# A change to a kernel

A Trainium2 kernel in raw Bass. Each change is traced through the code before it is run; then its result is given, and at the end why.

## The inputs

From the reference program:

~~~python
kernel_name = 'mk_audio_tower_d1_tok_audfeat256_r4_8ae835'
~~~

The reference program's inputs, by name, type and shape:

~~~text
x: float32 [64, 64, 256]
L0_tok_w: float32 [1, 64]
L0_tok_b: float32 [1]
L0_attn_wq: float32 [1024, 64]
L0_attn_wkv: float32 [128, 64]
L0_attn_wo: float32 [64, 1024]
L0_attn_q_norm_w: float32 [64]
L0_attn_k_norm_w: float32 [64]
L0_ffn_router_w: float32 [8, 64]
L0_ffn_w1: float32 [8, 64, 64]
L0_ffn_b1: float32 [8, 64]
L0_ffn_w2: float32 [8, 64, 64]
L0_ffn_b2: float32 [8, 64]
~~~

## The kernel

This version passes the check below. Parts that the changes do not touch are left out, as marked.

~~~python
from contextlib import ExitStack
import numpy as np
import concourse.bass as bass
from concourse import mybir
F32 = mybir.dt.float32
F32R = mybir.dt.float32r
I32 = mybir.dt.int32
ALU = mybir.AluOpType
ACT = mybir.ActivationFunctionType
AX = mybir.AxisListType.X
B, F, TIME, K = 64, 64, 256, 8
W = TIME // K
D = F
H = 16
E = 8
P = 128
NPAIR = H // 2
HALVES = 2
RB = B // HALVES
NT = RB * W // P
TOK = NT * P
NJ = B // 2 // HALVES
EPS_LN = 1e-5
EPS_RMS = 1.1920929e-07
# ... lines 25 to 30 stand in the diff
    [0, P, D, D, W, 32, (E // 2) * P, NPAIR * 32, E]).tolist()
def shape_constants():
    c = np.zeros((P, C_END), np.float32)
# ... lines 34 to 36 left out
    theta = np.arange(W, dtype=np.float32)[:, None] * freqs[None, :].astype(np.float32)
    cos, sin = np.cos(theta).astype(np.float32), np.sin(theta).astype(np.float32)
    c[:, C_COS:C_SIN] = np.repeat(cos, 2, axis=1)[p % W]
    c[:, C_SIN:C_MASK] = (np.repeat(sin, 2, axis=1) * np.tile([-1.0, 1.0], D // 2))[p % W]
    c[:, C_MASK:C_ROW] = np.where(np.arange(W)[None, :] <= (p % W)[:, None], 0.0, NEG)
    q = np.arange(32)
    c[:, C_ROW:C_SELC] = (p[:, None] % 64) == (32 * (q // 16) + q % 16)[None, :]
    for pr in range(E // 2):
# ... lines 45 to 48 left out
        for h2 in range(2):
# ... lines 50 to 52 left out
    for h2 in range(2):
# ... lines 54 to 58 left out
def pe_order():
    jobs = []
    def add(region, *key):
        jobs.append((key, region))
    turn = [0]
    def add01(*key):
        add("P%d" % (turn[0] % 2), *key)
        turn[0] += 1
    def attention(hf, extra, between={}):
        for T in range(NT + 4):
            if T < NT:
                add01("S", hf, T)
            if 3 <= T < NT + 3:
# ... lines 72 to 78 stand in the diff
    def one(region, *key):
        return lambda: add(region, *key)
    add("B5", "score", 0)
    add("P2", "wb", 0, 0)
    add("P0", "wb", 0, 1)
    add("B4", "hT", 0)
    add("P2", "wb", 0, 2)
    add("B5", "xT", 0)
    add("P2", "wb", 0, 3)
    turn[0] = 1
    add01("A", 0, 0, 0)
# ... lines 90 to 96 left out
    add("B4", "kv", 1)
    add("B5", "score", 1)
    add01("A", 0, 1, 2)
    add01("A", 0, 1, 3)
    for k in range(8):
        add01("D", 0, k)
        if k == 0:
            add("B5", "ss", 0)
        if k in (1, 3, 5, 7):
            add("P2", "wb", 1, k // 2)
        if k == 4:
# ... lines 108 to 115 stand in the diff
    for q in range(4):
        add01("A", 1, 1, q)
        if q == 0:
            add("B4", "yT", 1)
    add("P2", "KT", 1)
    for k in range(8):
        add01("D", 1, k)
        if k == 0:
            add("B5", "ss", 1)
        if k == 4:
            add("B4", "ssT", 1)
# ... lines 127 to 155 stand in the diff
def audio_tower(nc, x, tok_w_t, tok_b, wq_t, wkv_t, wo_t, q_norm_w, k_norm_w, router_t, w1_t, b1_t, w2, b2,
                const, rot, out):
    jobs = pe_order()
    region_of, use_of, uses = {}, {}, {}
    for key, region in jobs:
        uses[region] = uses.get(region, 0) + 1
        region_of[key], use_of[key] = region, uses[region]
    with ExitStack() as ctx:
        def sb(name, shape, dt=F32):
            return ctx.enter_context(nc.sbuf_tensor(name, shape, dt))
        def sem(name):
            return ctx.enter_context(nc.semaphore(name))
        ps = {r: ctx.enter_context(nc.psum_tensor("ps_" + r, [P, 1024], F32)) for r in ("P0", "P1", "P2")}
        ps |= {r: ctx.enter_context(nc.psum_tensor("ps_" + r, [P, 512], F32)) for r in ("B4", "B5")}
        filled = {r: sem("filled_" + r) for r in ps}
        freed = {r: sem("freed_" + r) for r in ps}
        qr_sb = sb("qr_sb", [P, RB, NPAIR, W])
        raw = qr_sb[:, :, :, :].rearrange("p b a t -> p (b a t)")
        wq_raw, wkv_raw, w1_raw, router_raw = (raw[:, a:b] for a, b in ((0, 1024), (1024, 1152), (1152, 1664), (1664, 1672)))
# ... lines 175 to 180 left out
        norm_w = sb("norm_w", [P, 2, D])
        key_gain = sb("key_gain", [P, D])
        tokb_sb = sb("tokb_sb", [P, 1])
        wz = sb("wz", [P, 64])
        wqT = sb("wqT", [P, 2, H * D], F32R)
        wkvT = sb("wkvT", [P, 2, P], F32R)
        routerT = sb("routerT", [P, 2, E], F32R)
        w1s = sb("w1s", [P, 2, E * D], F32R)
# ... lines 189 to 196 left out
        prod = sb("prod", [P, 2, 4 * TIME])
        pooledT = sb("pooledT", [P, NJ * W])
        after_x = x_sb[:, :, :].rearrange("p j t -> p (j t)")
        value_block = after_x[:, 0:RB * P].rearrange("p (b m) -> p b m", b=RB)
# ... lines 201 to 213 left out
        kv_sb = sb("kv_sb", [P, NT, P])
# ... lines 215 to 223 left out
        xs2 = xs
        rt = sb("rt", [P, 8, NT, E])
        r1 = sb("r1", [P, 6, NT])
# ... lines 227 to 236 stand in the diff
        block = ctx.enter_context(nc.Block())
        def wait_filled(eng, *key):
            r = region_of[key]
            eng.wait_ge(filled[r], use_of[key])
            return ps[r]
        def is_freed(*key):
            return freed[region_of[key]]
        def wait_freed(eng, *key):
            eng.wait_ge(freed[region_of[key]], use_of[key])
        def rotated(k):
            return qr_sb[:, :, :, 4 * k:4 * k + 4].rearrange("p b a t -> p t a b")
        def square_slot_free(eng, hf, p):
            if p >= SQ_RING:
                eng.wait_ge(S["squares_used"], (NPAIR - 1) * hf + p - SQ_RING + 1)
            elif hf:
                wait_filled(eng, "PT", 0, NT - 1)
# ... lines 253 to 268 stand in the diff
            sp.dma_start(woT[:, :, :], wo_t.rearrange("p (a m) -> p a m", a=NPAIR)).then_inc(s_wo, 16)
            sp.wait_ge(S["zeroed"], 1)
            sp.dma_start(b2_sb[0:E, :], b2).then_inc(s_wff, 16)
            sp.dma_start(b2_sb[E:2 * E, :], b2).then_inc(s_wff, 16)
            ov = out.rearrange("(J j c) w f -> c j w J f", c=2, j=4)
            n = 0
            for s, (t0, nt) in enumerate(SEG):
                wait_freed(sp, "zT", s)
                r = h2_sb[:, t0:t0 + nt, :].rearrange("p (J c) f -> p c J f", c=2)
                for c in range(2):
                    for j4 in range(4):
                        sp.dma_start(ov[c, j4, :, t0 // 2:(t0 + nt) // 2, :],
                                     r[32 * j4:32 * j4 + 32, c, :, :]).then_inc(s_out, 16)
                        n += 16
            sp.wait_ge(s_out, n)
        @block.gpsimd
        def _(pool):
            def rows(n):
                return prob[:, n % PROB_RING, :, :, :, :].rearrange("p g j h s -> p (g j h) s")
            def scale(hf, T):
# ... lines 289 to 292 left out
                nc.gpsimd.tensor_tensor(rows(n), rows(n), r.unsqueeze(2).to_broadcast([P, 16, W]),
                                        ALU.mult).then_inc(S["logits_ready"], 1)
            def normalise(hf, T):
                n = NT * hf + T
                pool.wait_ge(S["prob_sums"], n + 1)
                nc.gpsimd.tensor_tensor(rows(n), rows(n), row_stat[:, n % PROB_RING, 2, :].unsqueeze(2).to_broadcast([P, 16, W]),
                                        ALU.mult).then_inc(S["prob_ready"], 1)
            nc.gpsimd.memset(wz[:, :], 0.0).then_inc(S["wz_zero"], 1)
            nc.gpsimd.memset(b2_sb[:, :], 0.0).then_inc(S["zeroed"], 1)
            def squares(hf, p):
                wait_freed(pool, "A", hf, 0, p // 2)
                square_slot_free(pool, hf, p)
                nc.gpsimd.tensor_tensor(sq_sb[:, p % SQ_RING, 0:512], q_sb[:, p, 0:512], q_sb[:, p, 0:512],
                                        ALU.mult).then_inc(S["q_squared_p"], 1)
            steps = [0]
            def link(ins):
                steps[0] += 1
                ins.then_inc(S["pool_link"], 1)
                pool.wait_ge(S["pool_link"], steps[0])
            def rope(hf):
                wait_freed(pool, "kv", 2 * hf)
                wait_freed(pool, "kv", 2 * hf + 1)
                mul = nc.gpsimd.tensor_tensor
                k, b = kv_sb[:, :, 0:D], key_tmp[:, :, :]
                cos, sin = (cst[:, o:o + D].unsqueeze(1).to_broadcast([P, NT, D]) for o in (C_COS, C_SIN))
                kp, bp, sp_ = (a.rearrange("p n (i c) -> p n i c", c=2) for a in (k, b, sin))
                for c in range(2):
                    link(mul(bp[:, :, :, c], kp[:, :, :, 1 - c], sp_[:, :, :, c], ALU.mult))
# ... lines 321 to 335 stand in the diff
                    for p in range(NPAIR):
                        squares(hf, p)
                for T in range(NT + 1):
                    if T < NT:
                        scale(hf, T)
                    if T >= 1:
# ... lines 342 to 351 stand in the diff
                act.dma_start(wq_raw[r, :], wq_t).then_inc(s_wq, 16)
                act.dma_start(wkv_raw[r, :], wkv_t).then_inc(s_wsm, 16)
                act.dma_start(router_raw[r, :], router_t).then_inc(s_wsm, 16)
            act.dma_start(norm_w[:, 0, :], q_norm_w.rearrange("(a d) -> a d", a=1).to_broadcast([P, D])).then_inc(s_wsm, 16)
            act.dma_start(norm_w[:, 1, :], k_norm_w.rearrange("(a d) -> a d", a=1).to_broadcast([P, D])).then_inc(s_wsm, 16)
            def copy(o, i):
# ... lines 358 to 363 stand in the diff
                nc.scalar.activation(pool_w[r, :], score_sb[r, :], ACT.Exp).then_inc(S["pool_exp"], 1)
            def h_out(q):
                t = wait_filled(act, "hT", q)
                copy(h_sb[:, 4 * q:4 * q + 4, :], t[:, 0:256].rearrange("p (n f) -> p n f", f=D)).then_inc(is_freed("hT", q), 1)
            def xs_hi(q):
                t = wait_filled(act, "xT", q)
                if q >= 2:
                    wait_filled(act, "A", 0, 1, 3)
                    wait_filled(act, "kv", 1)
                copy(xs[:, 512 * (q % 2):512 * (q % 2) + 512], t[:, :]).then_inc(S["xs_hi"], 1)
# ... lines 374 to 380 stand in the diff
                t = wait_filled(act, "KT", hf)
                act.wait_ge(S["zeroed"], 3)
                if hf:
                    wait_filled(act, "S", 0, NT - 1)
                for h2 in range(2):
                    r = slice(64 * h2, 64 * h2 + 64)
                    i = copy(key_block[r, 0:RB, W * h2:W * h2 + W], t[r, :].rearrange("p (b s) -> p b s", s=W))
                i.then_inc(is_freed("KT", hf), 1)
            def q_out(hf, c, q):
                t = wait_filled(act, "A", hf, c, q)
                if hf and q == 0:
                    wait_filled(act, "OP", c)
                copy(q_sb[:, 2 * q:2 * q + 2, 512 * c:512 * c + 512], t[:, :].rearrange("p (a n) -> p a n", a=2))\
                    .then_inc(is_freed("A", hf, c, q), 1)
            def q_square(hf, p):
                wait_freed(act, "A", hf, 1, p // 2)
                square_slot_free(act, hf, p)
                nc.scalar.activation(sq_sb[:, p % SQ_RING, 512:1024], q_sb[:, p, 512:1024],
                                     ACT.Square).then_inc(S["q_squared"], 1)
            def qr_out(hf, k):
                t = wait_filled(act, "D", hf, k)
# ... lines 402 to 410 stand in the diff
                    wait_filled(act, "PV", 0, NT - 1)
# ... lines 412 to 421 stand in the diff
                act.wait_ge(S["logits_ready"], n + 1)
                e = prob[:, n % PROB_RING, :, :, :, :].rearrange("p g j h s -> p (g j h s)")
                nc.scalar.activation(e, e, ACT.Exp).then_inc(S["prob_exp"], 1)
            def attended_out(hf, T):
                t = wait_filled(act, "PV", hf, T)
                if T == 0:
                    wait_filled(act, "D", hf, 7)
                copy(o_sb[:, :, P * T:P * T + P].rearrange("p a (j t) -> p j a t", j=4),
                     t[:, :].rearrange("p (j a t) -> p j a t", j=4, a=NPAIR)).then_inc(is_freed("PV", hf, T), 1)
# ... lines 431 to 434 left out
            def attn(hf, extra):
                for T in range(NT + 4):
                    if 3 <= T < NT + 3:
                        probT_out(hf, T - 3)
                    if T >= 4:
                        attended_out(hf, T - 4)
                    if T < NT:
                        exp_out(hf, T)
                    for f in extra.get(T, []):
                        f()
            def y_out(q):
                t = wait_filled(act, "OP", q)
                if q == 2:
                    wait_filled(act, "zT", 0)
                o = 256 * (q % 2)
                copy(y_sb[:, o:o + 256], t[:, 0:256]).then_inc(is_freed("OP", q), 1)
            def xs2_hi(s):
                t0, nt = SEG[s]
                t = wait_filled(act, "x2T", s)
                if s == 0:
                    wait_filled(act, "A", 1, 1, 3)
                    wait_filled(act, "kv", 3)
                elif s == 1:
                    wait_filled(act, "L1", 0, 3)
                    wait_filled(act, "lg", 0)
                copy(xs2[:, P * (t0 % NT):P * (t0 % NT + nt)], t[:, 0:P * nt]).then_inc(S["xs2_hi"], 1)
            def gate_exp(s):
                nt = SEG[s][1]
                wait_freed(act, "lg", s)
                nc.scalar.activation(rt[:, 0, 0:nt, :], rt[:, 0, 0:nt, :], ACT.Exp).then_inc(S["gate_exp"], 1)
            def gateT_out(s):
                t0, nt = SEG[s]
                t = wait_filled(act, "cT", s)
                if s:
                    wait_filled(act, "L2", 0)
                act.wait_ge(S["zeroed"], 4)
                copy(gateT[0:2 * E, P * (t0 % NT):P * (t0 % NT + nt)], t[0:2 * E, 0:P * nt]).then_inc(is_freed("cT", s), 1)
# ... lines 472 to 478 stand in the diff
                    n = 8 // nt
                    for a in range(n):
                        pr = n * i + a
                        ins = nc.scalar.activation(hid[:, pr, P * (t0 % NT):P * (t0 % NT + nt)],
                                                   t[:, P * nt * a:P * nt * (a + 1)], ACT.Gelu, bias=b1_sb[:, pr:pr + 1])
                    ins.then_inc(is_freed("L1", s, i), 1)
            def z_out(s):
                n = 64 * SEG[s][1]
                o = 256 * (s == 2)
                t = wait_filled(act, "L2", s)
# ... lines 489 to 504 stand in the diff
            q_out(0, 0, 0)
            h_out(1)
            for q in range(1, 4):
                q_out(0, 0, q)
            xs_hi(1)
            q_out(0, 1, 0)
            q_out(0, 1, 1)
            kv_out(0)
            kv_out(1)
# ... lines 514 to 547 stand in the diff
            xs2_hi(2)
            gate_exp(2)
            gelu(2)
            z_out(1)
            gateT_out(2)
            z_out(2)
        @block.vector
        def _(dve):
            chain = [0]
            def link(ins):
                chain[0] += 1
                ins.then_inc(S["dve_link"], 1)
                dve.wait_ge(S["dve_link"], chain[0])
            tt, ts, red, stt = (nc.vector.tensor_tensor, nc.vector.tensor_scalar, nc.vector.tensor_reduce,
# ... lines 562 to 564 left out
            def rsqrt(y, v, t):
                link(ts(t.bitcast(I32), v.bitcast(I32), 1, None, ALU.logical_shift_right))
                link(ts(y.bitcast(I32), t.bitcast(I32), -1.0, float(RSQRT_MAGIC), ALU.mult, ALU.add))
                for step in range(3):
                    link(tt(t, y, y, ALU.mult))
                    link(stt(out=t, in0=t, scalar=-0.5, in1=v, op0=ALU.mult, op1=ALU.mult))
                    last = stt(out=y, in0=t, scalar=1.5, in1=y, op0=ALU.add, op1=ALU.mult)
                    if step < 2:
                        link(last)
                return last
            dve.wait_ge(s_cst, 16)
# ... lines 576 to 595 stand in the diff
                sc, pw = score_sb[r, :], pool_w[r, :]
                mx, sm, inv = (win_stat[r, i, :] for i in range(3))
                dve.wait_ge(s_tokw, 48)
                ts(sc, t[r, 0:TIME], tokb_sb[r, :], None, ALU.add).then_inc(is_freed("score", hf), 1)
                wait_freed(dve, "score", hf)
                v = sc.rearrange("p (w k) -> p w k", k=K)
                link(red(mx, v, AX, ALU.max))
                tt(v, v, bc(mx, K), ALU.subtract).then_inc(S["score_shift"], 1)
                dve.wait_ge(S["pool_exp"], hf + 1)
                v = pw.rearrange("p (w k) -> p w k", k=K)
                link(red(sm, v, AX, ALU.add))
                link(nc.vector.reciprocal(inv, sm))
                link(tt(v, v, bc(inv, K), ALU.mult))
                other = slice(64 - 64 * hf, 128 - 64 * hf)
                link(nc.vector.tensor_copy(pool_ws[r, hf, :], pw))
                tt(pool_ws[other, hf, :], pw, pool_ws[r, hf, :].bitcast(F32), ALU.subtract)\
                    .then_inc(S["pool_w_ready"], 1)
            def pool_sum(hf, i):
                n = 4 * hf + i
# ... lines 615 to 627 stand in the diff
                link(red(sm, h, AX, ALU.add))
                link(ts(nm, sm, 1.0 / D, None, ALU.mult))
                link(tt(dev, h, bc(nm, D), ALU.subtract))
                link(tt(sqd, dev, dev, ALU.mult))
                link(red(ss, sqd, AX, ALU.add))
                link(ts(v, ss, 1.0 / D, EPS_LN, ALU.mult, ALU.add))
                link(rsqrt(y, v, t))
                d2 = dev.unsqueeze(2).to_broadcast([P, nt, 2, D])
                y2 = y.unsqueeze(2).unsqueeze(3).to_broadcast([P, nt, 2, D])
                return tt(o, d2, y2, ALU.mult)
            def ln1(q, nq):
                for i in range(q, q + nq):
                    wait_freed(dve, "hT", i)
                if q == 2:
                    wait_filled(dve, "xT", 1)
                c = 4 * (q % 2)
                layernorm(ln_sb[:, c:c + 4 * nq, :, :], h_sb[:, 4 * q:4 * (q + nq), :], 4 * nq).then_inc(S["ln_ready"], nq)
            def xs_lo(q):
                t = wait_filled(dve, "xT", q)
                dve.wait_ge(S["xs_hi"], q + 1)
# ... lines 648 to 655 stand in the diff
                link(ts(v, ss, 1.0 / D, EPS_RMS, ALU.mult, ALU.add))
                link(rsqrt(y, v, t))
                a = ktmp[:, 0, :, :]
                link(tt(a, kv_sb[:, :, 0:D], bc(y, D), ALU.mult))
                if hf:
                    wait_filled(dve, "KT", 0)
                g = key_gain[:, :].unsqueeze(1).unsqueeze(1).to_broadcast([P, NT, 2, D])
                tt(kn[:, :, :, :], a.unsqueeze(2).to_broadcast([P, NT, 2, D]), g, ALU.mult)\
# ... lines 664 to 681 left out
            def shift(hf, T):
# ... lines 683 to 690 left out
                tt(e16, sv, m, ALU.add).then_inc(is_freed("S", hf, T), 1)
# ... lines 692 to 695 left out
                tt(e, e, bc(mx, W), ALU.subtract).then_inc(S["scores_shifted"], 1)
# ... lines 697 to 703 left out
            def attn(hf, extra):
                for T in range(NT + 1):
                    if T < NT:
                        shift(hf, T)
                    if T >= 1:
                        sums(hf, T - 1)
                    for f in extra.get(T, []):
                        f()
            def ln2(s):
                t0, nt = SEG[s]
                for q in range(t0 // 4, (t0 + nt) // 4):
                    t = wait_filled(dve, "yT", q)
                    tv = t[:, 0:256].rearrange("p (i c m) -> p c i m", c=2, m=D)
                    h, h2 = (b[:, 4 * q:4 * q + 4, :].rearrange("p (c i) m -> p c i m", c=2) for b in (h_sb, h2_sb))
                    tt(h2, tv, h, ALU.add).then_inc(is_freed("yT", q), 1)
                    wait_freed(dve, "yT", q)
                h2 = h2_sb[:, t0:t0 + nt, :]
                wait_filled(dve, *(("x2T", 0) if s else ("xT", 3)))
                o = ln2_sb[:, t0 % NT:t0 % NT + nt, :, :]
                layernorm(o, h2, nt).then_inc(S["ln2_ready"], 1)
                dve.wait_ge(S["ln2_ready"], s + 1)
                link(tt(h2, h2, o[:, :, 0, :], ALU.add))
            def xs2_lo(s):
                t0, nt = SEG[s]
                t = wait_filled(dve, "x2T", s)
                dve.wait_ge(S["xs2_hi"], s + 1)
                o = xs2[64:128, P * (t0 % NT):P * (t0 % NT + nt)]
                tt(o, t[64:128, 0:P * nt], o.bitcast(F32), ALU.subtract).then_inc(is_freed("x2T", s), 1)
            def router(s):
# ... lines 733 to 737 left out
                tt(rt[:, 0, 0:nt, :], lg, bc(m0, E), ALU.subtract).then_inc(is_freed("lg", s), 1)
            def top2(s):
# ... lines 740 to 743 left out
                dve.wait_ge(S["gate_exp"], s + 1)
# ... lines 745 to 764 left out
                tt(g[:, :, E:2 * E], cc, g[:, :, 0:E].bitcast(F32), ALU.subtract).then_inc(S["gate_ready"], 1)
            def gate_hidden(s, i):
                t0, nt = SEG[s]
                n = 8 // nt
                wait_freed(dve, "L1", s, i)
                t = wait_filled(dve, "cb", s, i)
                h = hid[:, n * i:n * (i + 1), P * (t0 % NT):P * (t0 % NT + nt)]
                tt(h, t[:, :].rearrange("p (a n) -> p a n", a=n), h, ALU.mult).then_inc(is_freed("cb", s, i), 1)
            def finish(s):
                t0, nt = SEG[s]
                t = wait_filled(dve, "zT", s)
                tv = t[:, 0:64 * nt].rearrange("p (i c m) -> p c i m", c=2, m=D)
                r = h2_sb[:, t0:t0 + nt, :].rearrange("p (c i) m -> p c i m", c=2)
# ... lines 778 to 784 stand in the diff
                pool_sum(0, 2)
                xs_lo(0)
# ... lines 787 to 801 stand in the diff
                query_scales(1)
# ... lines 803 to 817 stand in the diff
                for i in range(2):
                    gate_hidden(2, i)
                finish(2)
            blocks()
        @block.tensor
        def _(pe):
# ... lines 824 to 831 left out
            def score(hf):
                pe.wait_ge(s_tokw, 48)
                o = claim("score", hf)
                for g in range(2):
                    pe.wait_ge(s_x[hf][g], 16)
                    for jj in range(8):
                        i = mm(o[64 * hf + 32 * g:64 * hf + 32 * g + 32, 0:TIME], wz[:, 30 - 2 * jj:62 - 2 * jj],
                               x_sb[:, NJ * hf + 8 * g + jj, :], start=jj == 0, stop=jj == 7)
                done(i, "score", hf)
            def wb(hf, q):
                pe.wait_ge(S["selectors"], 1)
                pe.wait_ge(S["pool_w_ready"], hf + 1)
                o = claim("wb", hf, q)
                for j in range(4):
                    jj = 4 * q + j
                    i = mm(o[:, TIME * j:TIME * (j + 1)], row_sel[:, 2 * jj:2 * jj + 2, :].rearrange("p a f -> p (a f)"),
# ... lines 848 to 854 stand in the diff
                    i = turn(o[:, P * j:P * j + P], pooledT[:, c:c + P], ident)
                done(i, "hT", q)
            def xT(q):
                pe.wait_ge(S["ln_ready"], q + 1)
                o = claim("xT", q)
                for T in range(4):
                    i = turn(o[:, P * T:P * T + P], ln_sb[:, 4 * (q % 2) + T, :, :].rearrange("p c d -> p (c d)"), ident)
# ... lines 862 to 868 stand in the diff
                    for part in range(2):
# ... lines 870 to 876 stand in the diff
                    p = 2 * q + a
                    for part in range(2):
                        i = mm(o[:, 512 * a:512 * a + 512], wqT[:, part, P * p:P * p + P], xs[:, 512 * c:512 * c + 512],
# ... lines 880 to 904 left out
            def Dj(hf, k):
                pe.wait_ge(s_rot, 16)
# ... lines 907 to 910 left out
                qv = q_sb[:, :, :].rearrange("p a (b t) -> p a b t", t=W)
                for t in range(4):
# ... lines 913 to 919 stand in the diff
                    wait_freed(pe, "D", hf, 6)
                    wait_freed(pe, "D", hf, 7)
                    wait_freed(pe, "KT", hf)
                o = claim("S", hf, T)
                for g in range(2):
                    for j4 in range(4):
                        b = 4 * T + j4
                        i = mm(o[:, 512 * g + P * j4:512 * g + P * j4 + P],
# ... lines 928 to 938 left out
                                 ident)
                done(i, "PT", hf, T)
# ... lines 941 to 947 stand in the diff
                           probT[:, n % 2, j4 // 2, :, :].rearrange("p g n -> p (g n)"), start=True, stop=True)
                done(i, "PV", hf, T)
            def OP(q):
                wait_freed(pe, "PV", q // 2, 4 * (q % 2) + 3)
                pe.wait_ge(s_wo, 16)
# ... lines 953 to 972 left out
            def lg(s):
# ... lines 974 to 976 left out
                for T in range(nt):
                    c = P * (t0 % NT + T)
                    for part in range(2):
                        i = mm(o[:, E * T:E * T + E], xs2[:, c:c + P], routerT[:, part, :],
                               start=part == 0, stop=part == 1)
                done(i, "lg", s)
            def cT(s):
                t0, nt = SEG[s]
                pe.wait_ge(S["gate_ready"], s + 1)
                o = claim("cT", s)
                for T in range(nt):
                    i = turn(o[0:2 * E, P * T:P * T + P], gate[:, t0 + T, :].bitcast(F32), ident)
                done(i, "cT", s)
# ... lines 990 to 996 stand in the diff
                    for part in range(2):
                        ins = mm(o[:, 512 * c:512 * c + 512], w1s[:, part, P * pr:P * pr + P],
                                 xs2[:, x0:x0 + 512], start=part == 0, stop=part == 1)
                done(ins, "L1", s, i)
            def cb(s, i):
                t0, nt = SEG[s]
                pe.wait_ge(S["selectors"], 2)
                wait_freed(pe, "cT", s)
                o = claim("cb", s, i)
                for c in range(2):
                    pr, x0 = (i, 512 * c) if nt == 8 else (2 * i + c, P * (t0 % NT))
                    ins = mm(o[:, 512 * c:512 * c + 512], expert_sel[:, pr, :], gateT[:, x0:x0 + 512], start=True, stop=True)
# ... lines 1009 to 1015 stand in the diff
                for c in range(2):
                    mm(o[64 * c:64 * c + 64, 0:n], b2_sb[:, :], gateT[:, col[c]:col[c] + n].bitcast(F32),
                       start=True, stop=False)
                for pr in range(4):
                    wait_freed(pe, "cb", s, pr * nt // 8)
                    for c in range(2):
                        i = mm(o[64 * c:64 * c + 64, 0:n], w2_sb[:, pr, :], hid[:, pr, col[c]:col[c] + n],
                               start=False, stop=pr == 3)
                done(i, "L2", s)
            run = {"score": score, "wb": wb, "hT": hT, "xT": xT, "kv": kv, "A": A,
                   "KT": KT, "ss": lambda hf: None, "ssT": ssT, "D": Dj, "S": Sj, "PT": PT, "PV": PV, "OP": OP,
# ... lines 1027 to 1048 left out
~~~

## The check

Each version is built for the chip and then run in the instruction-level simulator with its race detector on. The run must end, and the outputs must be finite and agree with the reference within bounds. A version can fail by a data race, a semaphore race, a deadlock, NaN or inf, wrong values, a read of memory that it has not written, or a refusal by the build. The simulator fills memory that was never written with NaN and refuses most reads of bytes that still belong to an earlier tile.

## Change 1, to the kernel above

~~~diff
--- before.py
+++ after.py
@@ -25,6 +25,7 @@
 NEG = -1e30
 RSQRT_MAGIC = 0x5F3759DF
 SEG = [(0, NT), (NT, NT // 2), (NT + NT // 2, NT // 2)]
+GPSIMD_SUMS = [(2,), (1, 2)]
 SQ_RING = 4
 PROB_RING = 4
 C_ID, C_COS, C_SIN, C_MASK, C_ROW, C_SELC, C_ONES, C_IDX, C_END = np.cumsum(
@@ -72,7 +73,9 @@
                 add("B4", "PT", hf, T - 3)
             for f in between.get(T, []):
                 f()
-            if T >= 4:
+            if T > NT:
+                add01("PV", hf, T - 4)
+            elif T >= 4:
                 add("P2", "PV", hf, T - 4)
             for f in extra.get(T, []):
                 f()
@@ -108,8 +111,8 @@
             add("B4", "ssT", 0)
         if k == 6:
             add("P2", "KT", 0)
-    attention(0, {1: [one("B5", "hT", 2), one("B5", "hT", 3)], 4: [one("B5", "xT", 2), one("B5", "xT", 3)],
-                  5: [one("B5", "kv", 2), one("B5", "kv", 3)],
+    attention(0, {1: [one("B5", "hT", 2), one("B4", "hT", 3)], 4: [one("B5", "xT", 2)], 5: [one("B5", "xT", 3)],
+                  6: [one("B5", "kv", 2)], 7: [one("B5", "kv", 3)],
                   8: [one("B5", "OP", 0)], 9: [lambda: add01("A", 1, 0, 0), lambda: add01("A", 1, 0, 1)],
                   10: [lambda: add01("A", 1, 0, 2)], 11: [lambda: add01("A", 1, 0, 3), one("B4", "yT", 0)]})
     add("B5", "OP", 1)
@@ -127,29 +130,30 @@
             add("P2", "x2T", 0)
         if k == 6:
             add("B5", "lg", 0)
-    for i in range(4):
-        add01("L1", 0, i)
-    add("P2", "cT", 0)
-    attention(1, {**{i: [one("P2", "cb", 0, i)] for i in range(4)},
-                  4: [one("B5", "L2", 0)], 6: [one("B4", "zT", 0)],
+    add01("L1", 0, 0)
+    add01("L1", 0, 1)
+    add("P2", "L1", 0, 2)
+    attention(1, {0: [one("P2", "L1", 0, 3)], 1: [one("P2", "cT", 0), one("P2", "cb", 0, 0)],
+                  2: [one("P2", "cb", 0, 1)], 3: [one("P2", "cb", 0, 2)], 4: [one("P2", "cb", 0, 3)],
+                  5: [one("B5", "L2", 0)], 6: [one("B4", "zT", 0)],
                   7: [one("B5", "OP", 2)], 10: [one("B5", "x2T", 1)], 11: [one("B5", "lg", 1)]},
               {8: [one("B4", "yT", 2)]})
     add("B5", "OP", 3)
+    add("B4", "yT", 3)
     for i in range(2):
         add01("L1", 1, i)
-    add("B4", "yT", 3)
     add("P2", "cT", 1)
-    for i in range(2):
-        add("P2", "cb", 1, i)
+    add("P2", "cb", 1, 0)
     add("B5", "x2T", 2)
+    add("P2", "cb", 1, 1)
     add("B4", "lg", 2)
     for i in range(2):
         add01("L1", 2, i)
     add("B5", "L2", 1)
+    add("P2", "cT", 2)
+    add("P2", "cb", 2, 0)
     add("B4", "zT", 1)
-    add("P2", "cT", 2)
-    for i in range(2):
-        add("P2", "cb", 2, i)
+    add("P2", "cb", 2, 1)
     add("B5", "L2", 2)
     add("B4", "zT", 2)
     return jobs
@@ -227,10 +231,10 @@
         gate = sb("gate", [P, HALVES * NT, 2 * E], F32R)
         hid = rot_sb[:, :, :].rearrange("p t m -> p (t m)").rearrange("p (r n) -> p r n", r=E // 2)
         z_sb = y_sb
-        s_cst, s_rot, s_tokw, s_wq, s_wsm, s_wff, s_wo, s_out = (
-            sem(n) for n in ("cst_in", "rot_in", "tokw_in", "wq_in", "wsmall_in", "wffn_in", "wo_in", "out_stored"))
+        s_cst, s_rot, s_tokw, s_wq, s_wsm, s_w1, s_wff, s_wo, s_out = (
+            sem(n) for n in ("cst_in", "rot_in", "tokw_in", "wq_in", "wsmall_in", "w1_in", "wffn_in", "wo_in", "out_stored"))
         s_x = [[sem(f"x_in{h}{g}") for g in range(2)] for h in range(HALVES)]
-        names = ("wz_zero zeroed weights_hi weights_ready selectors dve_link score_shift pool_exp pool_w_ready pooled "
+        names = ("wz_zero zeroed weights_hi weights_ready selectors dve_link score_shift pool_exp pool_w_ready pooled pooled_p "
                  "ln_ready xs_hi kn_ready values_in q_squared q_squared_p squares_used keys_rotated pool_link scales_moved scores_shifted logits_ready prob_exp "
                  "prob_sums prob_ready ln2_ready xs2_hi gate_exp gate_ready").split()
         S = {n: sem(n) for n in names}
@@ -253,16 +257,12 @@
         @block.sync
         def _(sp):
             xv = x.rearrange("(j c) f t -> (c f) j t", c=2)
-            sp.wait_ge(S["wz_zero"], 1)
-            sp.dma_start(wz[0:64, 30:31], tok_w_t).then_inc(s_tokw, 16)
-            sp.dma_start(wz[64:128, 31:32], tok_w_t).then_inc(s_tokw, 16)
-            sp.dma_start(tokb_sb[:, :], tok_b.rearrange("(a o) -> a o", a=1).to_broadcast([P, 1])).then_inc(s_tokw, 16)
             for hf in range(HALVES):
                 for g in range(2):
                     j = NJ * hf + 8 * g
                     sp.dma_start(x_sb[:, j:j + 8, :], xv[:, j:j + 8, :]).then_inc(s_x[hf][g], 16)
-            sp.dma_start(w1_raw[0:64, :], w1_t).then_inc(s_wff, 16)
-            sp.dma_start(w1_raw[64:128, :], w1_t).then_inc(s_wff, 16)
+            sp.dma_start(w1_raw[0:64, :], w1_t).then_inc(s_w1, 16)
+            sp.dma_start(w1_raw[64:128, :], w1_t).then_inc(s_w1, 16)
             sp.dma_start(rot_sb[:, :, :], rot.rearrange("p (t m) -> p t m", t=W)).then_inc(s_rot, 16)
             sp.dma_start(w2_sb[:, :, :], w2.rearrange("(a e) f m -> (e f) a m", e=2)).then_inc(s_wff, 16)
             sp.dma_start(b1_sb[:, :], b1_t).then_inc(s_wff, 16)
@@ -321,15 +321,37 @@
                 link(mul(k, k, cos, ALU.mult))
                 link(mul(k, k, b, ALU.add))
                 mul(b, k, k, ALU.mult).then_inc(S["keys_rotated"], 1)
+            def lo_part(parts, raw_w):
+                nc.gpsimd.tensor_tensor(parts[:, 1, :], raw_w, parts[:, 0, :].bitcast(F32), ALU.subtract)\
+                    .then_inc(S["weights_ready"], 1)
+            def window_sum(hf, i):
+                n = 4 * hf + i
+                wait_freed(pool, "wb", hf, i)
+                v = prod[:, n % 2, :].rearrange("p (w k) -> p w k", k=K)
+                add_ = nc.gpsimd.tensor_tensor
+                link(add_(v[:, :, 0:4], v[:, :, 0:4], v[:, :, 4:8], ALU.add))
+                link(add_(v[:, :, 0:2], v[:, :, 0:2], v[:, :, 2:4], ALU.add))
+                if hf:
+                    wait_filled(pool, "hT", 1)
+                add_(pooledT[:, 4 * W * i:4 * W * (i + 1)].unsqueeze(2), v[:, :, 0:1], v[:, :, 1:2], ALU.add)\
+                    .then_inc(S["pooled_p"], 1)
+            for n, (parts, raw_w) in enumerate(((wqT, wq_raw), (wkvT, wkv_raw), (routerT, router_raw))):
+                pool.wait_ge(S["weights_hi"], n + 1)
+                lo_part(parts, raw_w)
+            window_sum(0, 2)
+            pool.wait_ge(s_w1, 32)
+            link(nc.gpsimd.tensor_copy(w1s[:, 0, :], w1_raw))
+            lo_part(w1s, w1_raw)
             pool.wait_ge(s_cst, 16)
             for p in range(4):
                 squares(0, p)
+            wait_freed(pool, "wb", 0, 3)
+            nc.gpsimd.memset(value_block[:, :, :], 0.0).then_inc(S["zeroed"], 1)
             rope(0)
-            pool.wait_ge(S["pooled"], 4)
-            nc.gpsimd.memset(value_block[:, :, :], 0.0).then_inc(S["zeroed"], 1)
             for p in range(4, NPAIR):
                 squares(0, p)
-            pool.wait_ge(S["pooled"], 7)
+            window_sum(1, 1)
+            window_sum(1, 2)
             nc.gpsimd.memset(key_block[:, :, :], 0.0).then_inc(S["zeroed"], 1)
             for hf in range(HALVES):
                 if hf:
@@ -342,10 +364,14 @@
                         normalise(hf, T - 1)
                 if hf == 0:
                     rope(1)
-                    pool.wait_ge(S["pooled"], 8)
+                    wait_filled(pool, "wb", 1, 3)
                     nc.gpsimd.memset(gateT[:, :].bitcast(F32), 0.0).then_inc(S["zeroed"], 1)
         @block.scalar
         def _(act):
+            act.wait_ge(S["wz_zero"], 1)
+            act.dma_start(wz[0:64, 30:31], tok_w_t).then_inc(s_tokw, 16)
+            act.dma_start(wz[64:128, 31:32], tok_w_t).then_inc(s_tokw, 16)
+            act.dma_start(tokb_sb[:, :], tok_b.rearrange("(a o) -> a o", a=1).to_broadcast([P, 1])).then_inc(s_tokw, 16)
             act.dma_start(cst[:, :], const).then_inc(s_cst, 16)
             for c in range(2):
                 r = slice(D * c, D * c + D)
@@ -358,6 +384,9 @@
                 return nc.scalar.activation(o, i, ACT.Copy)
             act.wait_ge(s_wq, 32)
             copy(wqT[:, 0, :], wq_raw).then_inc(S["weights_hi"], 1)
+            act.wait_ge(s_wsm, 16 * 6)
+            copy(wkvT[:, 0, :], wkv_raw).then_inc(S["weights_hi"], 1)
+            copy(routerT[:, 0, :], router_raw).then_inc(S["weights_hi"], 1)
             def pool_exp(hf):
                 r = slice(64 * hf, 64 * hf + 64)
                 act.wait_ge(S["score_shift"], hf + 1)
@@ -374,7 +403,7 @@
             def kv_out(q):
                 t = wait_filled(act, "kv", q)
                 if q == 2:
-                    act.wait_ge(S["values_in"], 2)
+                    act.wait_ge(S["values_in"], 4)
                 copy(kv_sb[:, 4 * (q % 2):4 * (q % 2) + 4, :], t[:, 0:512].rearrange("p (n f) -> p n f", f=P))\
                     .then_inc(is_freed("kv", q), 1)
             def keys_in(hf):
@@ -402,9 +431,9 @@
                 if k == 0 and hf:
                     wait_filled(act, "S", 0, NT - 1)
                 elif k == 0:
-                    act.wait_ge(S["weights_ready"], 5)
+                    act.wait_ge(S["weights_ready"], 4)
                 copy(rotated(k), t[:, :].rearrange("p (t a b) -> p t a b", t=4, a=NPAIR)).then_inc(is_freed("D", hf, k), 1)
-            def values_in(hf, half):
+            def values_in(hf, j4):
                 wait_freed(act, "kv", 2 * hf)
                 wait_freed(act, "kv", 2 * hf + 1)
                 if hf:
@@ -412,10 +441,9 @@
                 else:
                     act.wait_ge(S["zeroed"], 2)
                 vb = value_block[:, :, :].rearrange("p (n j) m -> p n j m", j=4)
-                for j4 in (2 * half, 2 * half + 1):
-                    for h2 in range(2):
-                        q = 2 * (j4 % 2) + h2
-                        i = copy(vb[32 * q:32 * q + 32, :, j4, D * h2:D * h2 + D], kv_sb[32 * j4:32 * j4 + 32, :, D:2 * D])
+                for h2 in range(2):
+                    q = 2 * (j4 % 2) + h2
+                    i = copy(vb[32 * q:32 * q + 32, :, j4, D * h2:D * h2 + D], kv_sb[32 * j4:32 * j4 + 32, :, D:2 * D])
                 i.then_inc(S["values_in"], 1)
             def exp_out(hf, T):
                 n = NT * hf + T
@@ -472,7 +500,7 @@
             def gelu(s):
                 t0, nt = SEG[s]
                 if s == 0:
-                    act.wait_ge(s_wff, 96)
+                    act.wait_ge(s_wff, 64)
                 wait_filled(act, *(("L2", 0) if s else ("D", 1, 7)))
                 for i in range(nt // 2):
                     t = wait_filled(act, "L1", s, i)
@@ -489,16 +517,17 @@
                 wait_filled(act, "yT", s + 1)
                 copy(z_sb[:, o:o + n], t[:, 0:n]).then_inc(is_freed("L2", s), 1)
             def squares_and_rotated(hf):
-                for p in range(4):
+                qr_out(hf, 0)
+                for p in range(4, 8):
                     q_square(hf, p)
-                qr_out(hf, 0)
-                q_square(hf, 4)
-                q_square(hf, 5)
-                qr_out(hf, 1)
-                q_square(hf, 6)
-                q_square(hf, 7)
-                qr_out(hf, 2)
-                qr_out(hf, 3)
+                for k in range(1, 4):
+                    qr_out(hf, k)
+            def queries_and_squares(hf, c1):
+                for q in c1:
+                    q_out(hf, 1, q)
+                    if q < 2:
+                        q_square(hf, 2 * q)
+                        q_square(hf, 2 * q + 1)
             pool_exp(0)
             h_out(0)
             xs_hi(0)
@@ -514,34 +543,31 @@
             q_out(0, 1, 2)
             pool_exp(1)
             q_out(0, 1, 3)
+            for p in range(4):
+                q_square(0, p)
             squares_and_rotated(0)
-            values_in(0, 0)
-            qr_out(0, 4)
-            qr_out(0, 5)
-            values_in(0, 1)
-            qr_out(0, 6)
-            qr_out(0, 7)
+            for k in range(4, 8):
+                values_in(0, k - 4)
+                qr_out(0, k)
             keys_in(0)
-            attn(0, {1: [lambda: h_out(2), lambda: h_out(3)], 4: [lambda: xs_hi(2), lambda: xs_hi(3)],
-                     5: [lambda: kv_out(2), lambda: kv_out(3)], 8: [lambda: y_out(0)],
+            attn(0, {1: [lambda: h_out(2), lambda: h_out(3)], 4: [lambda: xs_hi(2)], 5: [lambda: xs_hi(3)],
+                     6: [lambda: kv_out(2)], 7: [lambda: kv_out(3)], 8: [lambda: y_out(0)],
                      9: [lambda: q_out(1, 0, 0), lambda: q_out(1, 0, 1)], 10: [lambda: q_out(1, 0, 2)],
                      11: [lambda: q_out(1, 0, 3)]})
             y_out(1)
-            for q in range(4):
-                q_out(1, 1, q)
+            queries_and_squares(1, range(4))
+            squares_and_rotated(1)
             keys_in(1)
-            squares_and_rotated(1)
             qr_out(1, 4)
             xs2_hi(0)
             qr_out(1, 5)
             values_in(1, 0)
             qr_out(1, 6)
+            values_in(1, 1)
             gate_exp(0)
             qr_out(1, 7)
-            values_in(1, 1)
             gelu(0)
-            gateT_out(0)
-            attn(1, {5: [lambda: z_out(0)], 7: [lambda: y_out(2)], 10: [lambda: xs2_hi(1)], 11: [lambda: gate_exp(1)]})
+            attn(1, {0: [lambda: values_in(1, 2)], 1: [lambda: gateT_out(0), lambda: values_in(1, 3)], 5: [lambda: z_out(0)], 7: [lambda: y_out(2)], 10: [lambda: xs2_hi(1)], 11: [lambda: gate_exp(1)]})
             y_out(3)
             gelu(1)
             gateT_out(1)
@@ -576,20 +602,10 @@
             nc.vector.tensor_copy(row_sel[:, :, :], bc(cst[:, C_ROW:C_SELC], D)).then_inc(S["selectors"], 1)
             nc.vector.tensor_copy(expert_sel[:, :, :], cst[:, C_SELC:C_ONES].rearrange("p (a n) -> p a n", n=P))\
                 .then_inc(S["selectors"], 1)
-            def split(parts, raw_w):
-                link(nc.vector.tensor_copy(parts[:, 0, :], raw_w))
-                return tt(parts[:, 1, :], raw_w, parts[:, 0, :].bitcast(F32), ALU.subtract)
-            def attention_weights():
+            def key_gains():
                 dve.wait_ge(s_wsm, 16 * 6)
-                split(wkvT, wkv_raw).then_inc(S["weights_ready"], 1)
-                split(routerT, router_raw).then_inc(S["weights_ready"], 1)
-                stt(out=key_gain[:, :], in0=norm_w[:, 0, :], scalar=float(D) ** -0.5, in1=norm_w[:, 1, :],
-                    op0=ALU.mult, op1=ALU.mult).then_inc(S["weights_ready"], 1)
-                dve.wait_ge(S["weights_hi"], 1)
-                tt(wqT[:, 1, :], wq_raw, wqT[:, 0, :].bitcast(F32), ALU.subtract).then_inc(S["weights_ready"], 1)
-            def w1_split():
-                dve.wait_ge(s_wff, 96)
-                split(w1s, w1_raw).then_inc(S["weights_ready"], 1)
+                link(stt(out=key_gain[:, :], in0=norm_w[:, 0, :], scalar=float(D) ** -0.5, in1=norm_w[:, 1, :],
+                         op0=ALU.mult, op1=ALU.mult))
             def pool_softmax(hf):
                 r = slice(64 * hf, 64 * hf + 64)
                 t = wait_filled(dve, "score", hf)
@@ -615,13 +631,18 @@
                 t = wait_filled(dve, "wb", hf, i)
                 j = NJ * hf + 4 * i
                 pr = prod[:, n % 2, :]
+                sent = [m for m in range(n - 1) if m % 4 in GPSIMD_SUMS[m // 4]]
+                if sent:
+                    dve.wait_ge(S["pooled_p"], len(sent))
                 tt(pr, t[:, :], x_sb[:, j:j + 4, :].rearrange("p j t -> p (j t)"), ALU.mult)\
                     .then_inc(is_freed("wb", hf, i), 1)
                 wait_freed(dve, "wb", hf, i)
                 if hf and i == 0:
                     wait_filled(dve, "hT", 1)
-                i_ = red(pooledT[:, 4 * W * i:4 * W * (i + 1)], pr.rearrange("p (w k) -> p w k", k=K), AX, ALU.add)
-                i_.then_inc(S["pooled"], 1)
+                if i in GPSIMD_SUMS[hf]:
+                    return
+                red(pooledT[:, 4 * W * i:4 * W * (i + 1)], pr.rearrange("p (w k) -> p w k", k=K), AX, ALU.add)\
+                    .then_inc(S["pooled"], 1)
             def layernorm(o, h, nt):
                 sm, nm, ss, v, y, t = (stat[:, i, 0:nt] for i in range(6))
                 dev, sqd = ktmp[:, 0, 0:nt, :], ktmp[:, 1, 0:nt, :]
@@ -648,8 +669,6 @@
                 o = xs[64:128, 512 * (q % 2):512 * (q % 2) + 512]
                 tt(o, t[64:128, :], o.bitcast(F32), ALU.subtract).then_inc(is_freed("xT", q), 1)
             def keys(hf):
-                if hf == 0:
-                    dve.wait_ge(S["weights_ready"], 3)
                 dve.wait_ge(S["keys_rotated"], hf + 1)
                 ss, v, y, t = (stat[:, i, 0:NT] for i in range(4))
                 link(red(ss, key_tmp[:, :, :], AX, ALU.add))
@@ -778,7 +797,6 @@
                 tt(r, tv, r, ALU.add).then_inc(is_freed("zT", s), 1)
             def blocks():
                 pool_softmax(0)
-                attention_weights()
                 pool_sum(0, 0)
                 pool_sum(0, 1)
                 ln1(0, 1)
@@ -787,15 +805,15 @@
                 pool_sum(0, 3)
                 ln1(1, 1)
                 xs_lo(1)
-                w1_split()
                 pool_softmax(1)
+                key_gains()
                 keys(0)
                 pool_sum(1, 0)
                 pool_sum(1, 1)
                 ssq_out(0)
                 pool_sum(1, 2)
                 query_scales(0)
-                attn(0, {0: [lambda: pool_sum(1, 3)], 2: [lambda: ln1(2, 2)], 4: [lambda: xs_lo(2), lambda: xs_lo(3)]})
+                attn(0, {0: [lambda: pool_sum(1, 3)], 2: [lambda: ln1(2, 2)], 4: [lambda: xs_lo(2)], 5: [lambda: xs_lo(3)]})
                 keys(1)
                 ln2(0)
                 ssq_out(1)
@@ -803,15 +821,15 @@
                 xs2_lo(0)
                 router(0)
                 top2(0)
-                attn(1, {**{i: [lambda i=i: gate_hidden(0, i)] for i in range(4)}, 7: [lambda: finish(0)]})
+                attn(1, {**{i + 1: [lambda i=i: gate_hidden(0, i)] for i in range(4)}, 6: [lambda: finish(0)]})
                 ln2(1)
                 xs2_lo(1)
                 router(1)
                 top2(1)
                 ln2(2)
-                for i in range(2):
-                    gate_hidden(1, i)
+                gate_hidden(1, 0)
                 xs2_lo(2)
+                gate_hidden(1, 1)
                 router(2)
                 top2(2)
                 finish(1)
@@ -848,7 +866,10 @@
                            pool_ws[:, hf, :], start=True, stop=True)
                 done(i, "wb", hf, q)
             def hT(q):
-                pe.wait_ge(S["pooled"], 2 * (q + 1))
+                by_pool = sum(m % 4 in GPSIMD_SUMS[m // 4] for m in range(2 * q + 2))
+                pe.wait_ge(S["pooled"], 2 * q + 2 - by_pool)
+                if by_pool:
+                    pe.wait_ge(S["pooled_p"], by_pool)
                 o = claim("hT", q)
                 for j in range(2):
                     c = P * (2 * (q % 2) + j)
@@ -862,7 +883,7 @@
                 done(i, "xT", q)
             def kv(q):
                 wait_freed(pe, "xT", q)
-                pe.wait_ge(S["weights_ready"], 1)
+                pe.wait_ge(S["weights_ready"], 2)
                 o = claim("kv", q)
                 for T in range(4):
                     x_ = xs[:, 512 * (q % 2) + P * T:512 * (q % 2) + P * T + P]
@@ -870,7 +891,7 @@
                         i = mm(o[:, P * T:P * T + P], x_, wkvT[:, part, :], start=part == 0, stop=part == 1)
                 done(i, "kv", q)
             def A(hf, c, q):
-                pe.wait_ge(S["weights_ready"], 4)
+                pe.wait_ge(S["weights_ready"], 1)
                 wait_freed(pe, "xT", 2 * hf + c)
                 o = claim("A", hf, c, q)
                 for a in range(2):
@@ -913,7 +934,7 @@
                     i = mm(o[:, 256 * t:256 * t + 256], rot_sb[:, 4 * k + t, :], qv[:, :, :, 4 * k + t],
                            start=True, stop=True)
                 done(i, "D", hf, k)
-                for p in {0: (0, 1), 1: (2, 3), 2: (4, 5), 3: (6, 7)}.get(k, ()):
+                for p in {0: (0, 1, 2, 3), 2: (4, 5, 6, 7)}.get(k, ()):
                     square_sums(hf, p)
             def Sj(hf, T):
                 if T == 0:
@@ -941,7 +962,7 @@
             def PV(hf, T):
                 n = NT * hf + T
                 wait_freed(pe, "PT", hf, T)
-                pe.wait_ge(S["values_in"], 2 * (hf + 1))
+                pe.wait_ge(S["values_in"], 4 * (hf + 1))
                 o = claim("PV", hf, T)
                 for j4 in range(4):
                     i = mm(o[:, 256 * j4:256 * j4 + 256], value_block[:, 4 * T + j4, :],
@@ -990,7 +1011,7 @@
             def L1(s, i):
                 t0, nt = SEG[s]
                 wait_freed(pe, "x2T", s)
-                pe.wait_ge(S["weights_ready"], 5)
+                pe.wait_ge(S["weights_ready"], 4)
                 o = claim("L1", s, i)
                 for c in range(2):
                     pr, x0 = (i, 512 * c) if nt == 8 else (2 * i + c, P * (t0 % NT))
@@ -1009,7 +1030,7 @@
                 done(ins, "cb", s, i)
             def L2(s):
                 t0, nt = SEG[s]
-                pe.wait_ge(s_wff, 96)
+                pe.wait_ge(s_wff, 64)
                 o = claim("L2", s)
                 n = 64 * nt
                 col = [P * (t0 % NT) + n * c for c in range(2)]
~~~

### Trace

1. Hunks in order.
- `GPSIMD_SUMS` is added.
- Job order: PV for T > 8 goes to P0/P1. hT(3) moves to B4, and xT/kv are spread over T=4..7. L1(0,2), L1(0,3) go to P2, cT(0) and cb(0,i) move inside attention(1), and the tail is reordered.
- Semaphores: new `s_w1` and `pooled_p`.
- SP loses the token DMAs and ACT gains them.
- Pool takes the low weight parts, the w1 split, three window sums, and changed memset waits.
- ACT takes the high copies of wkvT/routerT, `values_in` in four parts, and a new squares order.
- DVE drops the weight splits and gets `key_gains` and a shorter `pool_sum`.
- PE thresholds change: `pooled`, `weights_ready`, `values_in`, `s_wff`, and the square sums.

2. DMA counts. `s_wff` now counts w2, b1 and two b2 loads: 4*16 = 64, matching both `wait_ge(s_wff, 64)`. `s_w1` gets 32, and Pool waits 32. `s_wsm` gets two wkv, two router and two norm loads = 96. The token loads still give 48, after `act.wait_ge(S["wz_zero"], 1)`, which depends only on Pool's first memset. SP still waits `zeroed` 1 before b2. All close.

3. Weights. ACT increments `weights_hi` for wqT, wkvT, routerT in that order; Pool waits 1, 2, 3, then adds `weights_ready` 1, 2, 3, and w1s gives 4. A waits 1, kv waits 2, L1 waits 4. Could qr_out(0,0) overwrite raw, which aliases `qr_sb`, too early? It waits 4, after every Pool read of raw, and the other raw reads are ACT's own copies, each already waited on by Pool. Within Pool, the w1s copy is linked before the subtraction. `key_gain` reads `norm_w`, not raw; its linked write precedes keys(0), so the removed wait of 3 is covered.

4. Legality of Pool writing F32R. `tensor_copy(w1s[:, 0, :], w1_raw)` and the subtractions are SBUF only, so the PSUM ban is met. The Trainium skill does not say how GpSimd rounds into float32r. In `w1s` the high part is whatever Pool stored, and the low part is raw minus that, the same arithmetic as before. A residual risk remains here.

5. Window sums, with n = 4*hf+i. Pool handles n = 2, 5, 6; DVE reduces 0, 1, 3, 4, 7. Slot reuse is n and n+2. At n=4 `sent` over m<3 is {2}: wait 1, and slot 0 is free. At n=5, slot 1 was last used by DVE's n=3. At n=6, slot 0 was last used by DVE's n=4. At n=7 `sent` over m<6 is {2,5}: wait 2, and slot 1 is free. Pool waits `wb` freed, which the product's completion increments. The three adds are separated by `link`; widths are 128x4, 128x2, 128x1, and the target `unsqueeze(2)` is 128x1.

6. hT thresholds. q=0: pooled 2. q=1: pooled 3, pooled_p 1. q=2: pooled 4, pooled_p 2. q=3: pooled 5, pooled_p 3. DVE produces exactly 5 and Pool exactly 3. pooledT for half 1 is written after hT(1) is filled, by Pool's own wait and by DVE's wait at i=0.

7. Memsets. `value_block` covers x_sb floats 0..4095, j 0..15. Does the new wait cover its readers? `wait_freed(pool, "wb", 0, 3)` follows the product of pool_sum(0,3), and DVE waited on all earlier products; score(0) was consumed before them. `key_block` formerly needed seven sums; now window_sum(1,2) waited for product n=6, and the older reductions precede it on DVE. gateT's wait on filled wb(1,3) alone says nothing of the n=7 product. However, rope(1) just before it waits kv(3) freed, which passes through xT(3), ln1 and hT(3), which waited pooled 5. So DVE's n=7 read is ordered. The gateT and key_block alias lines are left out, but for the gateT memset this chain covers all x_sb product reads.

8. First-half squares. ACT performs q_square 0..3, then qr_out 0, then squares 4..7. PE does D0, then sums 0..3. Pool squares 0..3 need A(0,0,0..1) only. Squares 4..7 need `squares_used` 1..4, which come after D0. D2 needs D0's region, freed by qr_out 0. Sums 4..7 follow D2 and need Pool's squares after rope(0), whose kv waits are on earlier ACT copies. No cycle. Window_sum(1,1) needs wb(1,1), issued after D3 and consumed after keys(0); rope(0) and the squares precede it on Pool. No cycle.

9. attention(0). hT(3) on B4 needs ssT(0) freed by query_scales(0). h_out(3) frees B4 at ACT T=1, before PT(0,0) at T=3. ln1(2,2) at T=2 gives ln_ready 4. xT(2) at T=4 is split by xs_hi(2), xs_lo(2) in step T=4; xT(3) does the same at T=5; kv(2) and kv(3) are copied at T=6, 7; OP(0) follows on B5 at T=8. kv_out(2) waits values_in 4, all produced earlier. At T=9 PV(0,5) precedes A(1,0,0) and A(1,0,1), and ACT runs attended_out(5) before those q_outs. T=10 and 11 match too.

10. Second-half preparation. q_square(1,0..3) follow q_out(1,1,0..1) and PT(0,7). Pool's squares come after rope(1) and the gateT memset. `squares_used` for p=4 needs 8, consistent with seven plus one. keys_in(1) is later, yet KT(1) holds only P2, next wanted by x2T(0), and ACT reaches keys_in before qr_out(1,4). values_in(1,2) and (1,3) run in T=0, 1; PV(1,0) waits 8 at T=4.

11. gelu(0) consumes L1(0,3) before ACT enters attn(1), while PE issues S(1,0) ahead of it. Is this a deadlock? P0/P1 turns make S(1,0) reuse L1(0,0)'s region, freed by gelu's first trip. Its printed waits are D 6, 7 and KT(1), all done on ACT earlier. L1(0,3) then needs L1(0,2) freed, also by gelu. It closes.

12. P2 in attention(1). cT(0) at T=1 is copied by gateT_out(0) at ACT T=1; cb(0,0) is consumed by DVE at T=1. PV(1,0) at T=4 follows cb(0,2) freed at T=3. cb(0,3) needs attended_out(1,0) at ACT T=4, before exp_out(4). gate_hidden(0,3) ends DVE T=4; L2(0) at T=5 feeds z_out(0), zT at T=6 and finish(0) at DVE T=6, freeing B4 for PT(1,4). DVE already did shift(6), so ACT is not blocked.

13. Tail. OP3, yT3, and L1(1,0..1) precede cT(1). cb(1,0) goes to gate_hidden(1,0), then xs2_lo(2), then gate_hidden(1,1), matching cb(1,0), x2T(2), cb(1,1). xs2_hi(2) follows gateT_out(1). L2(1) precedes cT(2), as z_out(1) precedes gateT_out(2). zT(1) precedes cb(2,1), as finish(1) precedes gate_hidden(2,0); cb(2,0) needs only cT(2). No cycle. Each PSUM region is claimed in turn, and L1 and PV fit two banks.

14. Nothing printed fails. The riskiest new access is Pool's in-place work on `prod`, closed by `dve.wait_ge(S["pooled_p"], len(sent))`. Residual risk is the F32R output on Pool and unseen aliases. The forecast is a pass.

Verdict before the run: it passes the check (chance of passing: 84 in 100).

### Result

The version passed the check.

## Why change 1 passed

A near version failed with a semaphore race:

~~~text
SemaphoreRace: Pool (I-110) waits for semaphore $115 wffn_in >= 32, which can be met by SP (I-56) (incremented it to 16), SP (I-57) (incremented it to 32) and also by SP (I-63) (incremented it to 80), SP (I-64) (incremented it to 96): on hardware the wait may pass after either.
~~~

From that version to this one:

~~~diff
--- before.py
+++ after.py
@@ -232,6 +232,6 @@
         hid = rot_sb[:, :, :].rearrange("p t m -> p (t m)").rearrange("p (r n) -> p r n", r=E // 2)
         z_sb = y_sb
-        s_cst, s_rot, s_tokw, s_wq, s_wsm, s_wff, s_wo, s_out = (
-            sem(n) for n in ("cst_in", "rot_in", "tokw_in", "wq_in", "wsmall_in", "wffn_in", "wo_in", "out_stored"))
+        s_cst, s_rot, s_tokw, s_wq, s_wsm, s_w1, s_wff, s_wo, s_out = (
+            sem(n) for n in ("cst_in", "rot_in", "tokw_in", "wq_in", "wsmall_in", "w1_in", "wffn_in", "wo_in", "out_stored"))
         s_x = [[sem(f"x_in{h}{g}") for g in range(2)] for h in range(HALVES)]
         names = ("wz_zero zeroed weights_hi weights_ready selectors dve_link score_shift pool_exp pool_w_ready pooled pooled_p "
@@ -262,6 +262,6 @@
                     j = NJ * hf + 8 * g
                     sp.dma_start(x_sb[:, j:j + 8, :], xv[:, j:j + 8, :]).then_inc(s_x[hf][g], 16)
-            sp.dma_start(w1_raw[0:64, :], w1_t).then_inc(s_wff, 16)
-            sp.dma_start(w1_raw[64:128, :], w1_t).then_inc(s_wff, 16)
+            sp.dma_start(w1_raw[0:64, :], w1_t).then_inc(s_w1, 16)
+            sp.dma_start(w1_raw[64:128, :], w1_t).then_inc(s_w1, 16)
             sp.dma_start(rot_sb[:, :, :], rot.rearrange("p (t m) -> p t m", t=W)).then_inc(s_rot, 16)
             sp.dma_start(w2_sb[:, :, :], w2.rearrange("(a e) f m -> (e f) a m", e=2)).then_inc(s_wff, 16)
@@ -340,5 +340,5 @@
                 lo_part(parts, raw_w)
             window_sum(0, 2)
-            pool.wait_ge(s_wff, 32)
+            pool.wait_ge(s_w1, 32)
             link(nc.gpsimd.tensor_copy(w1s[:, 0, :], w1_raw))
             lo_part(w1s, w1_raw)
@@ -501,5 +501,5 @@
                 t0, nt = SEG[s]
                 if s == 0:
-                    act.wait_ge(s_wff, 96)
+                    act.wait_ge(s_wff, 64)
                 wait_filled(act, *(("L2", 0) if s else ("D", 1, 7)))
                 for i in range(nt // 2):
@@ -1031,5 +1031,5 @@
             def L2(s):
                 t0, nt = SEG[s]
-                pe.wait_ge(s_wff, 96)
+                pe.wait_ge(s_wff, 64)
                 o = claim("L2", s)
                 n = 64 * nt
~~~

The easiest place to break is Pool's early read of `w1_raw`, which used to happen on DVE after `dve.wait_ge(s_wff, 96)`. That was the full total of six loads, so no subset could meet it. Pool now needs only the two w1 loads.

In the near version they shared `wffn_in` with w2, b1 and the two b2 loads, and Pool waited for 32. The message says SP (I-56) and SP (I-57) can meet that wait, and so can SP (I-63) and SP (I-64). Those last two, counted to 80 and 96, are likely the b2 loads, fifth and sixth in SP's order.

The passing version gives w1 its own `s_w1`. Two loads add 32 and `pool.wait_ge(s_w1, 32)` asks for all of it. The remaining four loads add 64 to `s_wff`, the whole total asked for by `gelu` and `L2`.

The deciding rule lies behind the message: among DMA increments on one semaphore, one that a `wait_ge` does not count must be ordered after that wait or after the increments that it counts. The Trainium skill's DMA page agrees for hardware: completion is not FIFO per issuing engine, and increments of DMAs in flight on one semaphore can fill a count early. The near version could therefore read unlanded `w1_raw` bytes on a chip (not run).

The trace in hindsight. The forecast was right. Step 2 decided it by recounting `s_w1` at 32 and `s_wff` at 64. It matched each wait to its full total but did not say why w1 has its own semaphore: on a shared one, other loads could meet Pool's wait for 32, which is the risk the split removes. One remark in step 1 is false: `cb(0,i)` already stood inside attention(1) and only moves one T later, while `cT(0)` does move inside. Nothing in the verdict rests on it, since step 12 uses the right places. Step 14 named `prod` as the riskiest access; its wait is sound, but the near run broke at the w1 wait. Step 9 relied on `query_scales(0)` freeing ssT, whose body is left out. The pass settles, for the simulator only, step 4's doubt about Pool writing F32R and step 14's doubt about unseen aliases.

To carry over. When a consumer is moved ahead of some DMAs that share its semaphore, check that each increment its wait does not count is ordered after the wait or after the increments it counts. If not, give the loads it needs their own semaphore, and recount every remaining full-total wait.
